# A change to a kernel

A Trainium2 kernel in raw Bass. Each change is traced through the code before it is run; then its result is given, and at the end why.

## The inputs

From the reference program:

~~~python
kernel_name = 'mk_adaln_ffn_d1_seqx_r8_1d7a0b'
~~~

The reference program's inputs, by name, type and shape:

~~~text
x: float32 [8, 128, 256]
cond_2048: float32 [8, 256]
L0_cond_Wq: float32 [128, 128]
L0_cond_Wo: float32 [128, 128]
L0_ffn_gate_w: float32 [32, 256]
L0_ffn_w1: float32 [32, 256, 176]
L0_ffn_w2: float32 [32, 176, 256]
L0_ffn_w3: float32 [32, 256, 176]
L0_ffn_sw1: float32 [256, 352]
L0_ffn_sw2: float32 [352, 256]
L0_ffn_sw3: float32 [256, 352]
~~~

## The kernel

This version passes the check below. Parts that the changes do not touch are left out, as marked.

~~~python
from contextlib import ExitStack
import concourse.bass as bass
from concourse import mybir
F32 = mybir.dt.float32
F32R = mybir.dt.float32r
I32 = mybir.dt.int32
U32 = mybir.dt.uint32
ALU = mybir.AluOpType
ACT = mybir.ActivationFunctionType
AX = mybir.AxisListType
P = 128
NB, D, T = 8, 128, 256
NH, DK = 8, 16
E, TOPK, CAP = 32, 6, 256
INTER, SI = 176, 352
TOK = NB * D
STEPS = NB * NH // 2
ROW = T + E + 1
TRASH = E * CAP
YROWS = TOK + CAP
DV = DK + 1
HL = 32 + NB
HEADW = 112
C_ID, C_UP = 0, 128
C_SEL = 256
C_IOTA = C_SEL + 4 * P
C_SPLIT = C_IOTA + E
C_TRASH = C_SPLIT + 2
C_DIAG = C_TRASH + 1
NCONST = C_DIAG + NB
def wait_apart(engine, signal, value, met, met_value):
    if not isinstance(value, int):
        register = engine.alloc_register()
        engine.reg_add(register, value, 0)
        value = register
    engine.wait_ge(met, met_value)
    engine.wait_ge(signal, value)
def build(nc, x, cond, wq, wo, gate_w, w1, w2, w3, sw1, sw2, sw3, cst, csti, out):
    ctx = ExitStack()
    with ctx:
        def sb(name, shape, dt=F32):
            return ctx.enter_context(nc.sbuf_tensor(name, shape, dt))
        def sem(name):
            return ctx.enter_context(nc.semaphore(name))
        rows_dram = nc.dram_tensor("expert_rows", [TRASH + P, ROW], F32).ap()
        y_dram = [nc.dram_tensor(f"y{i}", [YROWS, T], F32).ap() for i in range(2)]
        ps = ctx.enter_context(nc.psum_tensor("ps", [P, 8, 512], F32))
        X = sb("X", [P, NB, T])
        XFT = sb("XFT", [P, 2, TOK])
        SW13 = sb("SW13", [P, 2, 2, SI])
        SW2 = sb("SW2", [P, 3, T])
        RING = 4
        TAIL = INTER - HEADW
        W1 = [sb(f"W1_{i}", [P, 2, INTER + TAIL]) for i in range(RING)]
        W3 = [sb(f"W3_{i}", [P, 2, INTER]) for i in range(RING)]
        W2A = [sb(f"W2A_{i}", [HEADW, T]) for i in range(RING)]
        W2B = [sb(f"W2B_{i}", [INTER - HEADW, T]) for i in range(RING)]
        XB = [sb(f"XB{i}", [P, 2, ROW]) for i in range(RING)]
        C = sb("C", [P, NCONST])
        CI = sb("CI", [P, NB + 2], I32)
        IDENT = C[:, C_ID:C_ID + P]
        ZERO = sb("ZERO", [P, T])
        FILL = sb("FILL", [P, 2, ROW])
        s_w = sem("shared_weights_loaded")
        s_ew = [sem(f"expert_weights_loaded{i}") for i in range(RING)]
        s_xb = [sem(f"expert_rows_loaded{i}") for i in range(RING)]
        s_yzero = sem("y_zeroed")
        def load_expert(sp, e, m):
            w3e = w3[e].rearrange("(k p) n -> p k n", p=P)
            sp.dma_start(W1[m][:, :, 0:INTER], w1[e].rearrange("(k p) n -> p k n", p=P)).then_inc(s_ew[m], 16)
            sp.dma_start(W1[m][:, :, INTER:INTER + TAIL], w3e[:, :, HEADW:INTER]).then_inc(s_ew[m], 16)
            sp.dma_start(W3[m][:], w3e).then_inc(s_ew[m], 16)
            sp.dma_start(W2A[m][:], w2[e, 0:HEADW, :]).then_inc(s_ew[m], 16)
            sp.dma_start(W2B[m][:], w2[e, HEADW:INTER, :]).then_inc(s_ew[m], 16)
        def load_rows(sp, e, m):
            sp.dma_start(XB[m][:], rows_dram[bass.ds(e * CAP, CAP)].rearrange("(k p) c -> p k c", p=P)).then_inc(s_xb[m], 16)
        attention(nc, sb, sem, ps, x, cond, wq, wo, gate_w, sw1, sw2, sw3, cst, csti,
                  rows_dram, y_dram, X, XFT, SW13, SW2, C, CI, IDENT, ZERO, FILL, s_w, s_yzero,
                  load_expert, load_rows)
        experts(nc, sb, sem, ps, y_dram, X, XB, W1, W3, W2A, W2B, IDENT, s_ew, s_xb, s_yzero,
                load_expert, load_rows, out)
def attention(nc, sb, sem, ps, x, cond, wq, wo, gate_w, sw1, sw2, sw3, cst, csti,
              rows_dram, y_dram, X, XFT, SW13, SW2, C, CI, IDENT, ZERO, FILL, s_w, s_yzero,
              load_expert, load_rows):
    with ExitStack() as ctx:
        def sb(name, shape, dt=F32):
            return ctx.enter_context(nc.sbuf_tensor(name, shape, dt))
        MASKB = sb("MASKB", [P, NB, T])
        XM = sb("XM", [P, NB, T])
        XI = sb("XI", [P, NB, T])
        INVC = sb("INVC", [HL, T])
        INVD = sb("INVD", [HL, NB, T], F32R)
        XV = sb("XV", [P, T])
        COND = sb("COND", [HL, T])
        WQ = sb("WQ", [P, D])
        WO = sb("WO", [P, D])
        WOT = sb("WOT", [P, P])
        GW = sb("GW", [E, T])
        GWT = sb("GWT", [P, 2, E])
        MASKT = sb("MASKT", [P, 2, NB])
        WQT = sb("WQT", [P, D])
        WQR = sb("WQR", [P, 4, 2, 4, DK])
        SEL = sb("SEL", [8, 2, 2, P], F32R)
        UP = sb("UP", [P, P], F32R)
        MASKED = sb("MASKED", [NB, 1])
        XS = sb("XS", [P, HL])
        SV = sb("SV", [HL, 2, 4, 32], F32R)
        HI = sb("HI", [P, 2, T], F32R)
        QA = sb("QA", [P, 4, T], F32R)
        QB = sb("QB", [P, 4, T], F32R)
        VS = sb("VS", [P, 2, NH, DV])
        VP = sb("VP", [P, 2, NH, DV])
        EX = sb("EX", [P, 4, 2, 2, T])
        NEGMAX = sb("NEGMAX", [P, 2, 2])
        NM2 = sb("NM2", [P, 2, 2, 2])
        NMT = sb("NMT", [8, P], F32R)
        U = sb("U", [P, 2, T])
        RDEN = sb("RDEN", [P, 2 * NH, 1])
        CTX = sb("CTX", [P, 2, P])
        CTT = sb("CTT", [P, T])
        PAY = sb("PAY", [P, ROW])
        YT = sb("YT", [P, 2, P])
        LG = sb("LG", [P, E])
        TOP = sb("TOP", [P, 8])
        TOPI = sb("TOPI", [P, 8], U32)
        TOPF = sb("TOPF", [P, 8])
        NTOP = sb("NTOP", [P, 1])
        ESUM = sb("ESUM", [P, 1])
        RSUM = sb("RSUM", [P, 1])
        ES = sb("ES", [P, E])
        ONEH = sb("ONEH", [P, TOPK, E])
        PICK = sb("PICK", [P, TOPK, E])
        CHOSEN = sb("CHOSEN", [P, E], F32R)
        BEFORE = sb("BEFORE", [P, E], F32R)
        ONES = sb("ONES", [P, P], F32R)
        PLACE = sb("PLACE", [P, TOPK])
        FITS = sb("FITS", [P, TOPK])
        SLOTF = sb("SLOTF", [P, TOPK])
        SLOT = sb("SLOT", [P, TOPK], I32)
# ... lines 140 to 156 left out
        s_svl = sem("masked_v_split")
        s_cond = sem("condition_loaded")
        s_zero = sem("paddings_zeroed")
        s_vs = sem("v_staged")
        s_u = sem("pv_copied")
        s_ut = sem("pv_transposed")
        s_pj = sem("q_projected")
# ... lines 164 to 194 left out
        NG = 3
        GW_ = [min(P, SI - i * P) for i in range(NG)]
        CH = TOK // T
        SGS = [sb(f"SGS{i}", [P, T]) for i in range(2)]
        HS = sb("HS", [P, NG, T])
# ... lines 200 to 204 left out
        B_PO, B_PJ, B_NM, B_FIN = 4, 5, 6, 7
        def scores(t2):
            return ps[:, 2 * t2:2 * t2 + 2, :]
        block = ctx.enter_context(nc.Block())
        @block.sync
        def _(sp):
            sp.dma_start(WQ[:], wq).then_inc(s_wload, 16)
            sp.dma_start(C[:], cst).then_inc(s_wload, 16)
            sp.dma_start(X[:, 0, :], x[0]).then_inc(s_first, 16)
            sp.dma_start(MASKB[:, 0, :], cond[0:1, :].broadcast_to([P, T])).then_inc(s_first, 16)
            sp.dma_start(WO[:], wo).then_inc(s_wload, 16)
            sp.dma_start(GW[:], gate_w).then_inc(s_wload, 16)
            sp.wait_ge(s_zero, 1)
            for n in range(2):
                sp.dma_start(COND[32 * n:32 * n + NB, :], cond).then_inc(s_cond, 16)
            sp.dma_start(CI[:], csti).then_inc(s_wload, 16)
            sp.dma_start(X[:, 1:NB, :], x[1:NB].rearrange("b p t -> p b t")).then_inc(s_x0, 16)
            sp.dma_start(MASKB[:, 1:NB, :].rearrange("p b t -> p (b t)"),
                         cond.rearrange("(a b) t -> a (b t)", a=1)[:, T:NB * T].broadcast_to([P, (NB - 1) * T])).then_inc(s_mask, 16)
            sp.wait_ge(s_pre, 1)
            for k in range(2):
                sp.dma_start(rows_dram[0:TRASH].rearrange("(e k p) c -> k p e c", k=2, p=P)[k],
                             FILL[:, k:k + 1, :].broadcast_to([P, E, ROW])).then_inc(s_rowfill, 16)
            for y in y_dram:
                sp.dma_start(y.rearrange("(n p) t -> p n t", p=P),
                             ZERO[:].unsqueeze(1).broadcast_to([P, YROWS // P, T])).then_inc(s_yzero, 16)
            for i, w in enumerate((sw1, sw3)):
                sp.dma_start(SW13[:, :, i, :], w.rearrange("(k p) n -> p k n", p=P)).then_inc(s_w, 16)
            for i in range(3):
                k = min(P, SI - i * P)
                sp.dma_start(SW2[0:k, i, :], sw2[i * P:i * P + k, :]).then_inc(s_w, 16)
            for e in range(4):
                load_expert(sp, e, e)
            sp.wait_ge(s_scat, 16 * TOPK * NB)
            for e in range(4):
                load_rows(sp, e, e)
        @block.gpsimd
        def _(po):
            nc.gpsimd.memset(COND[:], 0.0).then_inc(s_zero, 1)
            order = [0]
            def link(ins):
                order[0] += 1
                ins.then_inc(s_pool, 1)
                po.wait_ge(s_pool, order[0])
            link(nc.gpsimd.memset(ZERO[:], 0.0))
            link(nc.gpsimd.memset(FILL[:], 0.0))
            po.wait_ge(s_wload, 80)
            nc.gpsimd.tensor_copy(FILL[:, :, ROW - 1], CI[:, NB:NB + 2].bitcast(F32)).then_inc(s_pre, 1)
            nc.gpsimd.memset(ONES[:].bitcast(F32), 1.0)
            nc.gpsimd.memset(BEFORE[:].bitcast(F32), 0.0)
            po.wait_ge(s_x0, 16)
            po.wait_ge(s_mask, 16)
            nc.gpsimd.tensor_tensor(XM[:, 1:NB, :], X[:, 1:NB, :], MASKB[:, 1:NB, :], ALU.mult).then_inc(s_xm, 1)
            po.wait_ge(s_eset, 1)
            def values(b, used):
                po.wait_ge(s_vs, b + 1)
                if used:
                    po.wait_ge(s_pv, 2 * b)
                nc.gpsimd.tensor_copy(VP[:, :, :, DK], MASKT[:, :, bass.ds(b, 1)].broadcast_to([P, 2, NH]))
                nc.gpsimd.tensor_copy(VP[:, :, :, 0:DK].rearrange("p k h d -> p (k h) d"),
                                      VS[:, :, :, 0:DK].rearrange("p k h d -> p (k h) d")).then_inc(s_ve, 1)
            values(0, False)
            po.wait_ge(s_xm0, 1)
            po.wait_ge(s_xm, 1)
            nc.gpsimd.tensor_tensor(XI[:], X[:], XM[:], ALU.subtract).then_inc(s_xi, 1)
            po.wait_ge(s_invc, 1)
            nc.gpsimd.tensor_tensor(INVD[:], INVC[:].unsqueeze(1).broadcast_to([HL, NB, T]),
                                    C[0:HL, C_DIAG:C_DIAG + NB].unsqueeze(2).broadcast_to([HL, NB, T]), ALU.mult).then_inc(s_invd, 1)
            po.wait_ge(s_rowfill, 32)
            def scatter(b, used):
                if used:
                    po.wait_ge(s_scat, 16 * TOPK * b)
                nc.gpsimd.tensor_copy(PAY[:, ROW - 1:ROW], CI[:, bass.ds(b, 1)].bitcast(F32)).then_inc(s_slot, 1)
                wait_apart(po, s_place, b + 1, s_rowfill, 32)
                nc.gpsimd.tensor_scalar(FITS[:], PLACE[:], float(CAP), None, ALU.is_lt).then_inc(s_slot, 1)
                nc.gpsimd.tensor_scalar(SLOTF[:], TOPF[:, 0:TOPK], float(CAP), C[:, C_TRASH:C_TRASH + 1],
                                        ALU.mult, ALU.subtract).then_inc(s_slot, 1)
                wait_apart(po, s_slot, 7 * b + 3, s_rowfill, 32)
                nc.gpsimd.tensor_tensor(SLOTF[:], SLOTF[:], PLACE[:], ALU.add).then_inc(s_slot, 1)
                wait_apart(po, s_slot, 7 * b + 4, s_rowfill, 32)
                nc.gpsimd.tensor_tensor(SLOTF[:], SLOTF[:], FITS[:], ALU.mult).then_inc(s_slot, 1)
                wait_apart(po, s_slot, 7 * b + 5, s_rowfill, 32)
                nc.gpsimd.tensor_scalar(SLOT[:], SLOTF[:], C[:, C_TRASH:C_TRASH + 1], None, ALU.add).then_inc(s_slot, 1)
                wait_apart(po, s_rs, b + 1, s_rowfill, 32)
                nc.gpsimd.tensor_scalar(PAY[:, T:T + E], ES[:], RSUM[:, 0:1], None, ALU.mult).then_inc(s_slot, 1)
                wait_apart(po, s_slot, 7 * b + 7, s_rowfill, 32)
                for k in range(TOPK):
                    po.indirect_dma_start(out=rows_dram, out_offset=bass.IndirectOffsetOnAxis(ap=SLOT[:, k:k + 1], axis=0),
                                          in_=PAY[:], in_offset=None).then_inc(s_scat, 16)
            values(1, True)
            values(2, True)
# ... lines 296 to 302 left out
            scatter(NB - 1, True)
            po.wait_ge(s_scat, 16 * TOPK * NB)
        @block.tensor
        def _(pe):
# ... lines 307 to 311 left out
            for k in range(2):
                nc.tensor.transpose(ps[:, B_PJ, 192 + k * NB:192 + (k + 1) * NB], COND[0:NB, k * P:(k + 1) * P],
                                    C[0:NB, C_ID:C_ID + NB])
            nc.tensor.transpose(ps[:, B_PJ, 256:256 + P], WO[:], IDENT).then_inc(s_tset, 1)
            def project(b, half):
                for i in range(2):
# ... lines 318 to 321 left out
            def project_v(b):
# ... lines 323 to 326 left out
                ins.then_inc(s_vp, 1)
            def score(b, j, free):
                if free:
                    pe.wait_ge(s_ex, 4 * b + j - 1)
# ... lines 331 to 364 left out
            def turn_max(b, j):
                pe.wait_ge(s_nm, 4 * b + j + 1)
                nc.tensor.transpose(ps[0:8, B_NM, 0:P], NM2[:].rearrange("p k r h -> p (k r h)"), IDENT).then_inc(s_nt, 1)
# ... lines 368 to 375 left out
            def turn_context(b):
                pe.wait_ge(s_ct, b + 1)
                for q in range(2):
                    ins = nc.tensor.transpose(ps[:, B_FIN, q * P:(q + 1) * P], CTX[:, q, :], IDENT)
                ins.then_inc(s_ctt, 1)
# ... lines 381 to 393 left out
            def count(b):
                pe.wait_ge(s_ch, b + 1)
                pe.wait_ge(s_y, b + 1)
                nc.tensor.matmul(ps[:, B_FIN, 0:E], UP[:], CHOSEN[:], start=True, stop=False)
                nc.tensor.matmul(ps[:, B_FIN, 0:E], ONES[:], BEFORE[:], start=False, stop=True).then_inc(s_ct2, 1)
            def step(b, j, has_prev, has_prev2, has_next, first=False):
                if j < 3:
                    score(b, j + 1, has_prev or j > 0)
                elif has_next:
                    score(b + 1, 0, True)
                shift(b, j)
                if j == 0 and has_prev2:
                    logits(b - 2)
                if j == 3 and has_prev:
                    turn_context(b - 1)
                if not has_prev and j == 1:
                    pe.wait_ge(s_xs, 1)
                    nc.tensor.matmul(ps[0:HL, B_FIN, 0:P], XS[:], WQT[:], start=True, stop=True).then_inc(s_svp, 1)
                if not has_prev and j == 2:
                    pe.wait_ge(s_svl, 1)
                    pe.wait_ge(s_invd, 1)
                if j == 2:
                    weigh(b, 0, has_prev)
                if j == 0 and has_prev:
                    weigh(b - 1, 1, True)
                if j == 0 and has_next:
                    pe.wait_ge(s_ab, 2 * b + 2)
                    project_v(b + 1)
                if j == 1:
                    if has_prev2:
                        count(b - 2)
                    if has_next:
                        pe.wait_ge(s_vs, b + 2)
                        project(b + 1, 0)
                if j == 2 and has_prev:
                    turn_sums(b - 1, has_prev2)
                if j == 3:
                    if has_next:
                        pe.wait_ge(s_ab, 2 * b + 3)
                        project(b + 1, 1)
                    if has_prev:
                        out_project(b - 1)
                if j < 3:
                    turn_max(b, j + 1)
                elif has_next:
                    turn_max(b + 1, 0)
# ... lines 440 to 510 left out
            def high(b, half, first=False):
                act.wait_ge(s_pj, 2 * b + 1 + half)
                if not first:
                    act.wait_ge(s_ab, 2 * b + half)
                nc.scalar.activation(HI[:].rearrange("p i t -> p (i t)"), ps[:, B_PJ, :], ACT.Copy).then_inc(s_hi, 1)
            def negmax(b, j):
                act.wait_ge(s_nt, 4 * b + j + 1)
                nc.scalar.activation(NMT[:], ps[0:8, B_NM, 0:P], ACT.Copy).then_inc(s_nc, 1)
# ... lines 519 to 524 left out
            def turned_x(b):
                act.wait_ge(s_vp, b)
                nc.scalar.activation(XV[:], XM[:, bass.ds(b, 1), :].rearrange("p a t -> p (a t)"), ACT.Copy).then_inc(s_xv, 1)
            def masked_sums():
                act.wait_ge(s_svp, 1)
                nc.scalar.activation(SV[:, :, :, 0:DK].rearrange("p g i d -> p (g i) d"),
                                     ps[0:HL, B_FIN, 0:P].rearrange("p (h d) -> p h d", h=NH), ACT.Copy).then_inc(s_sv, 1)
# ... lines 532 to 543 left out
            def keep_context(b):
                act.wait_ge(s_ctt, b + 1)
                nc.scalar.activation(CTT[:], ps[:, B_FIN, 0:T], ACT.Copy).then_inc(s_ctc, 1)
# ... lines 547 to 564 left out
            def step(b, j, has_prev, has_prev2, has_next, first=False):
                if j == 0 and has_next:
                    turned_x(b + 1)
                if j == 1 and has_next:
                    values(b + 1)
                if j == 3 and has_prev:
                    keep_context(b - 1)
                exps(b, j, has_prev)
                if j == 0 and has_prev:
                    keep_sums(b - 1, has_prev2)
                if j == 0 and has_prev2:
                    keep_logits(b - 2, not first)
                if j == 1 and has_next:
                    high(b + 1, 0)
                if j == 3 and has_next:
                    high(b + 1, 1)
                if j < 3:
                    negmax(b, j + 1)
                elif has_next:
                    negmax(b + 1, 0)
                if j == 0 and has_prev2:
                    router_exp(b - 2, not first)
                if j == 3 and has_prev:
                    keep_y(b - 1, has_prev2)
                if j == 1 and not has_prev:
                    masked_sums()
# ... lines 591 to 629 left out
        def _(dve):
            state = {"base": 0, "k": 0}
            def link(ins, apart=False):
                state["k"] += 1
                ins.then_inc(s_dve, 1)
                if apart:
                    wait_apart(dve, s_dve, state["base"] + state["k"], s_mask, 16)
                else:
                    dve.wait_ge(s_dve, state["base"] + state["k"])
# ... lines 639 to 685 left out
            def place(b):
# ... lines 687 to 689 left out
                nc.vector.tensor_tensor(BEFORE[:], BEFORE[:].bitcast(F32), CHOSEN[:].bitcast(F32), ALU.add)
                nc.vector.tensor_reduce(PLACE[:], PICK[:], AX.X, ALU.add).then_inc(s_place, 1)
                dve.wait_ge(s_es, b + 1)
                nc.vector.reciprocal(RSUM[:], ESUM[:]).then_inc(s_rs, 1)
            def x_sums():
                dve.wait_ge(s_xi, 1)
                link(nc.vector.tensor_reduce(XS[:, 0:NB], XI[:], AX.X, ALU.add))
                nc.vector.tensor_copy(XS[:, 32:HL], XS[:, 0:NB]).then_inc(s_xs, 1)
            def low_sums():
                dve.wait_ge(s_sv, 1)
                low = SV[32:HL, :, :, 0:DK].rearrange("p g i d -> p (g i) d")
                nc.vector.tensor_tensor(low, ps[32:HL, B_FIN, 0:P].rearrange("p (h d) -> p h d", h=NH), low.bitcast(F32),
                                        ALU.subtract).then_inc(s_svl, 1)
            def step(b, j, has_prev, has_prev2, has_next, first=False):
                if j < 3:
                    negmax(b, j + 1, True)
                elif has_next:
                    negmax(b + 1, 0, True)
                if j == 0 and not has_prev:
                    x_sums()
                if j == 1 and not has_prev:
                    low_sums()
                if j == 0 and has_prev2:
                    choose(b - 2, not first)
                if j == 1 and has_prev2:
                    place(b - 2)
                if j == 1 and has_next:
                    operands(b + 1, 0, True)
                if j == 2 and has_prev:
                    context(b - 1, has_prev2)
                if j == 3 and has_next:
                    operands(b + 1, 1, True)
# ... lines 722 to 726 left out
            nc.vector.tensor_copy(SV[0:NB, :, :, DK:DV].rearrange("p g i d -> p (g i) d"),
                                  MASKED[:].unsqueeze(1).broadcast_to([NB, NH, 1])).then_inc(s_invc, 1)
            operands(0, 0, False)
            operands(0, 1, False)
# ... lines 731 to 746 left out
            def shared_hidden(c, i):
                t = NG * c + i
                dve.wait_ge(s_ssg, t + 1)
                if c and i == 0:
                    dve.wait_ge(s_sdn, c)
                nc.vector.tensor_tensor(HS[0:GW_[i], i, :], SGS[t % 2][0:GW_[i], :], ps[0:GW_[i], 2 * (t % 2) + 1, 0:T],
                                        ALU.mult).then_inc(s_hs, 1)
            def shared_add(c):
                dve.wait_ge(s_sdn, c + 1)
                xc = X[:, 2 * c:2 * c + 2, :]
                nc.vector.tensor_tensor(xc, xc, ps[:, B_PJ, :].rearrange("p (s t) -> p s t", s=2), ALU.add).then_inc(s_res, 1)
            choose(NB - 2, True)
            shared_hidden(0, 0)
# ... lines 760 to 774 left out
                shared_hidden(3, i)
            shared_add(3)
PER_BATCH = 14
def experts(nc, sb, sem, ps, y_dram, X, XB, W1, W3, W2A, W2B, IDENT, s_ew, s_xb, s_yzero,
            load_expert, load_rows, out):
    TAIL = INTER - HEADW
    with ExitStack() as ctx:
        def sb(name, shape, dt=F32):
            return ctx.enter_context(nc.sbuf_tensor(name, shape, dt))
        RING = len(W1)
        META = [sb(f"META{i}", [P, 2, 2]) for i in range(RING)]
        XT = [sb(f"XT{i}", [P, 2, CAP]) for i in range(2)]
        SG = [sb(f"SG{i}", [P, 2, CAP]) for i in range(2)]
        HA = [sb(f"HA{i}", [P, CAP]) for i in range(2)]
        HB = [sb(f"HB{i}", [TAIL, CAP]) for i in range(2)]
        O = [sb(f"O{i}", [P, 2, T]) for i in range(RING)]
        YS = sb("YS", [P, 2, NB, T])
        s_tr = sem("rows_transposed")
        s_xt = sem("xt_ready")
        s_meta = sem("meta_ready")
        s_up = sem("up_ready")
        s_sg = sem("silu_ready")
        s_h = sem("h_ready")
        s_dn = sem("down_ready")
        s_o = sem("weighted_ready")
        s_acc = [sem(f"results_added{i}") for i in range(2)]
        s_yl = sem("y_loaded")
        s_fin = sem("final_ready")
        s_final_chain = sem("y_halves_added")
        s_out = sem("stored")
        B_UP, B_T, B_DN = 0, 4, 6
        block = ctx.enter_context(nc.Block())
        @block.sync
        def _(sp):
            with sp.Fori(0, (E - 4) // 4) as i:
                for m in range(4):
                    sp.wait_ge(s_meta, 4 * i + m + 1)
                    sp.wait_ge(s_tr, 4 * i + m + 1)
                    load_rows(sp, 4 * i + m + 4, m)
                    sp.wait_ge(s_dn, 4 * i + m + 1)
                    load_expert(sp, 4 * i + m + 4, m)
            for par in range(2):
                sp.wait_ge(s_acc[par], 16 * E)
            for n in range(2):
                sp.dma_start(YS[:, n], y_dram[n][0:TOK].rearrange("(b p) t -> p b t", p=P)).then_inc(s_yl, 16)
            for n in range(2):
                sp.wait_ge(s_fin, n + 1)
                h = NB // 2
                sp.dma_start(out[n * h:(n + 1) * h].rearrange("b p t -> p b t"), X[:, n * h:(n + 1) * h, :]).then_inc(s_out, 16)
            sp.wait_ge(s_out, 32)
        @block.gpsimd
        def _(po):
            po.wait_ge(s_yzero, 32)
            def add(e, m, par, used):
                if used:
                    wait_apart(po, s_acc[par], 16 * (e - m) + 32 * (m // 2), s_yzero, 32)
                wait_apart(po, s_o, e + 1, s_yzero, 32)
                for k in range(2):
                    po.indirect_dma_start(out=y_dram[par], out_offset=bass.IndirectOffsetOnAxis(
                        ap=META[m][:, k, 1:2].bitcast(I32), axis=0), in_=O[m][:, k, :], in_offset=None,
                        compute_op=ALU.add).then_inc(s_acc[par], 16)
            for e in range(4):
                add(e, e, e % 2, e >= 2)
            with po.Fori(1, E // 4) as i:
                for m in range(4):
                    add(4 * i + m, m, m % 2, True)
            for par in range(2):
                po.wait_ge(s_acc[par], 16 * E)
        @block.tensor
        def _(pe):
            def turn(e, m, free):
                pe.wait_ge(s_xb[m], 16 * (e // 4) + 16 if isinstance(e, int) else (e - m) * 4 + 16)
                if free:
                    pe.wait_ge(s_xt, e - 1)
                for st in range(2):
                    for k in range(2):
                        ins = nc.tensor.transpose(ps[:, B_T + m % 2, k * CAP + st * P:k * CAP + (st + 1) * P],
                                                  XB[m][:, st, k * P:(k + 1) * P], IDENT)
                ins.then_inc(s_tr, 1)
            def up(e, m, free):
                pe.wait_ge(s_ew[m], 80 * (e // 4) + 80 if isinstance(e, int) else (e - m) * 20 + 80)
                pe.wait_ge(s_xt, e + 1)
                if free:
                    pe.wait_ge(s_h, e - 1)
                b0 = B_UP + 2 * (m % 2)
                for lhs, dst in ((lambda k: W1[m][:, k, 0:P], ps[:, b0, 0:CAP]),
                                 (lambda k: W1[m][:, k, HEADW:INTER + TAIL], ps[:, b0, CAP:2 * CAP]),
                                 (lambda k: W3[m][:, k, 0:P], ps[:, b0 + 1, 0:CAP])):
                    for k in range(2):
                        ins = nc.tensor.matmul(dst, lhs(k), XT[m % 2][:, k, :], start=(k == 0), stop=(k == 1))
                ins.then_inc(s_up, 1)
            def down(e, m, free):
                pe.wait_ge(s_h, e + 1)
                if free:
                    pe.wait_ge(s_o, e - 1)
                for st in range(2):
                    cols = slice(st * P, (st + 1) * P)
                    dst = ps[:, B_DN + m % 2, st * T:(st + 1) * T]
                    nc.tensor.matmul(dst, HA[m % 2][0:HEADW, cols], W2A[m][:], start=True, stop=False)
                    ins = nc.tensor.matmul(dst, HB[m % 2][:, cols], W2B[m][:], start=False, stop=True)
                ins.then_inc(s_dn, 1)
            turn(0, 0, False)
            turn(1, 1, False)
            up(0, 0, False)
            turn(2, 2, True)
            up(1, 1, False)
            down(0, 0, False)
            turn(3, 3, True)
            up(2, 2, True)
            down(1, 1, False)
            with pe.Fori(0, (E - 4) // 4) as i:
                for m in range(4):
                    turn(4 * i + m + 4, m, True)
                    up(4 * i + m + 3, (m + 3) % 4, True)
                    down(4 * i + m + 2, (m + 2) % 4, True)
            up(E - 1, 3, True)
            down(E - 2, 2, True)
            down(E - 1, 3, True)
        @block.scalar
        def _(act):
            def rows(e, m, used):
                act.wait_ge(s_tr, e + 1)
                if used:
                    act.wait_ge(s_up, e - 1)
                nc.scalar.activation(XT[m % 2][:].rearrange("p k n -> p (k n)"), ps[:, B_T + m % 2, :], ACT.Copy).then_inc(s_xt, 1)
            def silu(e, m, used):
                act.wait_ge(s_up, e + 1)
                if used:
                    act.wait_ge(s_h, e - 1)
                nc.scalar.activation(SG[m % 2][:].rearrange("p k n -> p (k n)"), ps[:, B_UP + 2 * (m % 2), :], ACT.Silu).then_inc(s_sg, 1)
            rows(0, 0, False)
            rows(1, 1, False)
            silu(0, 0, False)
            rows(2, 2, True)
            silu(1, 1, False)
            rows(3, 3, True)
            silu(2, 2, True)
            with act.Fori(0, (E - 4) // 4) as i:
                for m in range(4):
                    rows(4 * i + m + 4, m, True)
                    silu(4 * i + m + 3, (m + 3) % 4, True)
            silu(E - 1, 3, True)
        @block.vector
        def _(dve):
            def meta(e, m, used):
                dve.wait_ge(s_xb[m], 16 * (e // 4) + 16 if isinstance(e, int) else (e - m) * 4 + 16)
                if used:
                    dve.wait_ge(s_acc[m % 2], 16 * (e - m) - 32 + 32 * (m // 2))
                nc.vector.tensor_copy(META[m][:, :, 1:2], XB[m][:, :, ROW - 1:ROW])
                nc.vector.tensor_copy(META[m][:, :, 0:1], XB[m][:, :, bass.ds(e + T, 1)]).then_inc(s_meta, 1)
            def hidden(e, m):
                dve.wait_ge(s_sg, e + 1)
                b0 = B_UP + 2 * (m % 2)
                nc.vector.tensor_tensor(HA[m % 2][:], SG[m % 2][:, 0, :], ps[:, b0 + 1, 0:CAP], ALU.mult)
                nc.vector.tensor_tensor(HB[m % 2][:], SG[m % 2][0:TAIL, 1, :], ps[64:64 + TAIL, b0, CAP:2 * CAP],
                                        ALU.mult).then_inc(s_h, 1)
            def weighted(e, m):
                dve.wait_ge(s_dn, e + 1)
                dve.wait_ge(s_meta, e + 1)
                for st in range(2):
                    ins = nc.vector.tensor_scalar(O[m][:, st, :], ps[:, B_DN + m % 2, st * T:(st + 1) * T],
                                                  META[m][:, st, 0:1], None, ALU.mult)
                ins.then_inc(s_o, 1)
            meta(0, 0, False)
            meta(1, 1, False)
            hidden(0, 0)
            meta(2, 2, False)
            hidden(1, 1)
            weighted(0, 0)
            meta(3, 3, False)
            hidden(2, 2)
            weighted(1, 1)
            with dve.Fori(0, (E - 4) // 4) as i:
                for m in range(4):
                    hidden(4 * i + m + 3, (m + 3) % 4)
                    weighted(4 * i + m + 2, (m + 2) % 4)
                    meta(4 * i + m + 4, m, True)
            hidden(E - 1, 3)
            weighted(E - 2, 2)
            weighted(E - 1, 3)
            dve.wait_ge(s_yl, 32)
            h = NB // 2
            for n in range(2):
                half = slice(n * h, (n + 1) * h)
                nc.vector.tensor_tensor(YS[:, 0, half, :], YS[:, 0, half, :], YS[:, 1, half, :], ALU.add).then_inc(s_final_chain, 1)
                dve.wait_ge(s_final_chain, n + 1)
                nc.vector.tensor_tensor(X[:, half, :], X[:, half, :], YS[:, 0, half, :], ALU.add).then_inc(s_fin, 1)
_INS = ["x", "cond_2048", "L0_cond_Wq", "L0_cond_Wo", "L0_ffn_gate_w", "L0_ffn_w1", "L0_ffn_w2", "L0_ffn_w3",
        "L0_ffn_sw1", "L0_ffn_sw2", "L0_ffn_sw3"]
# ... lines 964 to 970 left out
        for part in range(2):
# ... lines 972 to 982 left out
def kernel(**inputs):
# ... lines 984 to 990 left out
    for name, a in zip(_INS + ["constants", "token_numbers"], given):
        arrays[f"in_{name}"] = a
        args.append(nc.dram_tensor(f"in_{name}", a.shape, _mybir.dt.from_np(a.dtype), kind="ExternalInput").ap())
    out = nc.dram_tensor("out_0", (NB, D, T), _mybir.dt.float32, kind="ExternalOutput").ap()
# ... lines 995 to 998 left out
~~~

## The check

Each version is built for the chip and then run in the instruction-level simulator with its race detector on. The run must end, and the outputs must be finite and agree with the reference within bounds. A version can fail by a data race, a semaphore race, a deadlock, NaN or inf, wrong values, a read of memory that it has not written, or a refusal by the build. The simulator fills memory that was never written with NaN and refuses most reads of bytes that still belong to an earlier tile.

## Change 1, to the kernel above

~~~diff
--- before.py
+++ after.py
@@ -51,10 +51,8 @@
         SW2 = sb("SW2", [P, 3, T])
         RING = 4
         TAIL = INTER - HEADW
-        W1 = [sb(f"W1_{i}", [P, 2, INTER + TAIL]) for i in range(RING)]
-        W3 = [sb(f"W3_{i}", [P, 2, INTER]) for i in range(RING)]
-        W2A = [sb(f"W2A_{i}", [HEADW, T]) for i in range(RING)]
-        W2B = [sb(f"W2B_{i}", [INTER - HEADW, T]) for i in range(RING)]
+        WU = [sb(f"WU_{i}", [P, 2, 2 * INTER]) for i in range(RING)]
+        W2 = [sb(f"W2_{i}", [P, 2, T]) for i in range(RING)]
         XB = [sb(f"XB{i}", [P, 2, ROW]) for i in range(RING)]
         C = sb("C", [P, NCONST])
         CI = sb("CI", [P, NB + 2], I32)
@@ -67,20 +65,20 @@
         s_yzero = sem("y_zeroed")
         def load_expert(sp, e, m):
             w3e = w3[e].rearrange("(k p) n -> p k n", p=P)
-            sp.dma_start(W1[m][:, :, 0:INTER], w1[e].rearrange("(k p) n -> p k n", p=P)).then_inc(s_ew[m], 16)
-            sp.dma_start(W1[m][:, :, INTER:INTER + TAIL], w3e[:, :, HEADW:INTER]).then_inc(s_ew[m], 16)
-            sp.dma_start(W3[m][:], w3e).then_inc(s_ew[m], 16)
-            sp.dma_start(W2A[m][:], w2[e, 0:HEADW, :]).then_inc(s_ew[m], 16)
-            sp.dma_start(W2B[m][:], w2[e, HEADW:INTER, :]).then_inc(s_ew[m], 16)
+            sp.dma_start(WU[m][:, :, 0:INTER], w1[e].rearrange("(k p) n -> p k n", p=P)).then_inc(s_ew[m], 16)
+            sp.dma_start(WU[m][:, :, INTER:INTER + TAIL], w3e[:, :, HEADW:INTER]).then_inc(s_ew[m], 16)
+            sp.dma_start(WU[m][:, :, INTER + TAIL:2 * INTER], w3e[:, :, 0:HEADW]).then_inc(s_ew[m], 16)
+            sp.dma_start(W2[m][0:HEADW, 0, :], w2[e, 0:HEADW, :]).then_inc(s_ew[m], 16)
+            sp.dma_start(W2[m][:, 1, :], w2[e, HEADW:INTER, :].unsqueeze(0).broadcast_to([2, TAIL, T])).then_inc(s_ew[m], 16)
         def load_rows(sp, e, m):
             sp.dma_start(XB[m][:], rows_dram[bass.ds(e * CAP, CAP)].rearrange("(k p) c -> p k c", p=P)).then_inc(s_xb[m], 16)
         attention(nc, sb, sem, ps, x, cond, wq, wo, gate_w, sw1, sw2, sw3, cst, csti,
-                  rows_dram, y_dram, X, XFT, SW13, SW2, C, CI, IDENT, ZERO, FILL, s_w, s_yzero,
+                  rows_dram, y_dram, X, XFT, SW13, SW2, C, CI, IDENT, ZERO, FILL, W2, s_w, s_yzero,
                   load_expert, load_rows)
-        experts(nc, sb, sem, ps, y_dram, X, XB, W1, W3, W2A, W2B, IDENT, s_ew, s_xb, s_yzero,
+        experts(nc, sb, sem, ps, y_dram, X, XB, WU, W2, IDENT, s_ew, s_xb, s_yzero,
                 load_expert, load_rows, out)
 def attention(nc, sb, sem, ps, x, cond, wq, wo, gate_w, sw1, sw2, sw3, cst, csti,
-              rows_dram, y_dram, X, XFT, SW13, SW2, C, CI, IDENT, ZERO, FILL, s_w, s_yzero,
+              rows_dram, y_dram, X, XFT, SW13, SW2, C, CI, IDENT, ZERO, FILL, W2, s_w, s_yzero,
               load_expert, load_rows):
     with ExitStack() as ctx:
         def sb(name, shape, dt=F32):
@@ -157,6 +155,7 @@
         s_svl = sem("masked_v_split")
         s_cond = sem("condition_loaded")
         s_zero = sem("paddings_zeroed")
+        s_w2zero = sem("expert_paddings_zeroed")
         s_vs = sem("v_staged")
         s_u = sem("pv_copied")
         s_ut = sem("pv_transposed")
@@ -233,6 +232,7 @@
             for i in range(3):
                 k = min(P, SI - i * P)
                 sp.dma_start(SW2[0:k, i, :], sw2[i * P:i * P + k, :]).then_inc(s_w, 16)
+            sp.wait_ge(s_w2zero, 1)
             for e in range(4):
                 load_expert(sp, e, e)
             sp.wait_ge(s_scat, 16 * TOPK * NB)
@@ -241,6 +241,9 @@
         @block.gpsimd
         def _(po):
             nc.gpsimd.memset(COND[:], 0.0).then_inc(s_zero, 1)
+            for m in range(len(W2)):
+                ins = nc.gpsimd.memset(W2[m][:, 0, :], 0.0)
+            ins.then_inc(s_w2zero, 1)
             order = [0]
             def link(ins):
                 order[0] += 1
@@ -775,34 +778,67 @@
                 shared_hidden(3, i)
             shared_add(3)
 PER_BATCH = 14
-def experts(nc, sb, sem, ps, y_dram, X, XB, W1, W3, W2A, W2B, IDENT, s_ew, s_xb, s_yzero,
-            load_expert, load_rows, out):
+def experts(nc, sb, sem, ps, y_dram, X, XB, WU, W2, IDENT, s_ew, s_xb, s_yzero, load_expert, load_rows, out):
     TAIL = INTER - HEADW
+    POOLW = INTER + TAIL
     with ExitStack() as ctx:
         def sb(name, shape, dt=F32):
             return ctx.enter_context(nc.sbuf_tensor(name, shape, dt))
-        RING = len(W1)
+        RING = len(WU)
         META = [sb(f"META{i}", [P, 2, 2]) for i in range(RING)]
-        XT = [sb(f"XT{i}", [P, 2, CAP]) for i in range(2)]
+        O = [sb(f"O{i}", [P, 2, T]) for i in range(RING)]
+        XTH = [sb(f"XTH{i}", [P, 2, CAP], F32R) for i in range(2)]
+        XTL = [sb(f"XTL{i}", [P, 2, CAP], F32R) for i in range(2)]
+        WUH = [sb(f"WUH{i}", [P, 2, 2 * INTER], F32R) for i in range(2)]
+        WUL = [sb(f"WUL{i}", [P, 2, 2 * INTER], F32R) for i in range(2)]
+        W2H = [sb(f"W2H{i}", [P, 2, T], F32R) for i in range(2)]
+        W2L = [sb(f"W2L{i}", [P, 2, T], F32R) for i in range(2)]
         SG = [sb(f"SG{i}", [P, 2, CAP]) for i in range(2)]
-        HA = [sb(f"HA{i}", [P, CAP]) for i in range(2)]
+        HA = [sb(f"HA{i}", [HEADW, CAP]) for i in range(2)]
+        HAH = [sb(f"HAH{i}", [HEADW, CAP], F32R) for i in range(2)]
+        HAL = [sb(f"HAL{i}", [HEADW, CAP], F32R) for i in range(2)]
         HB = [sb(f"HB{i}", [TAIL, CAP]) for i in range(2)]
-        O = [sb(f"O{i}", [P, 2, T]) for i in range(RING)]
+        HBS = [sb(f"HBS{i}", [P, CAP], F32R) for i in range(2)]
         YS = sb("YS", [P, 2, NB, T])
         s_tr = sem("rows_transposed")
-        s_xt = sem("xt_ready")
+        s_xh = sem("xt_high_ready")
+        s_xl = sem("xt_low_ready")
+        s_wh = sem("up_weights_high_ready")
+        s_wlp = sem("up_weights_low_ready_pool")
+        s_wld = sem("up_weights_low_ready_vector")
+        s_w2h = sem("down_weights_high_ready")
+        s_w2l = sem("down_weights_low_ready")
         s_meta = sem("meta_ready")
         s_up = sem("up_ready")
         s_sg = sem("silu_ready")
         s_h = sem("h_ready")
+        s_hh = sem("h_high_ready")
+        s_hl = sem("h_low_ready")
         s_dn = sem("down_ready")
-        s_o = sem("weighted_ready")
+        s_oa = sem("first_half_weighted")
+        s_ob = sem("second_half_weighted")
         s_acc = [sem(f"results_added{i}") for i in range(2)]
         s_yl = sem("y_loaded")
         s_fin = sem("final_ready")
         s_final_chain = sem("y_halves_added")
         s_out = sem("stored")
         B_UP, B_T, B_DN = 0, 4, 6
+        def late(e, n):
+            return not isinstance(e, int) or e >= n
+        def loads(e, m, per):
+            return per * (e // 4) + per if isinstance(e, int) else (e - m) * (per // 4) + per
+        def pipeline(engine, step):
+            for x in range(4):
+                step(x, x)
+            with engine.Fori(0, (E - 4) // 4) as i:
+                for m in range(4):
+                    step(4 * i + m + 4, m)
+            for x in range(E, E + 3):
+                step(x, x % 4)
+        def at(part, x, m, behind):
+            e = x - behind
+            if not isinstance(x, int) or 0 <= e < E:
+                part(e, (m - behind) % 4)
         block = ctx.enter_context(nc.Block())
         @block.sync
         def _(sp):
@@ -811,7 +847,9 @@
                     sp.wait_ge(s_meta, 4 * i + m + 1)
                     sp.wait_ge(s_tr, 4 * i + m + 1)
                     load_rows(sp, 4 * i + m + 4, m)
-                    sp.wait_ge(s_dn, 4 * i + m + 1)
+                    sp.wait_ge(s_wlp, 4 * i + m + 1)
+                    sp.wait_ge(s_wld, 4 * i + m + 1)
+                    sp.wait_ge(s_w2l, 4 * i + m + 1)
                     load_expert(sp, 4 * i + m + 4, m)
             for par in range(2):
                 sp.wait_ge(s_acc[par], 16 * E)
@@ -825,133 +863,157 @@
         @block.gpsimd
         def _(po):
             po.wait_ge(s_yzero, 32)
-            def add(e, m, par, used):
-                if used:
-                    wait_apart(po, s_acc[par], 16 * (e - m) + 32 * (m // 2), s_yzero, 32)
-                wait_apart(po, s_o, e + 1, s_yzero, 32)
+            def add(e, m):
+                if late(e, 2):
+                    wait_apart(po, s_acc[m % 2], (16 * (e - m) if late(e, 4) else 0) + 32 * (m // 2), s_yzero, 32)
+                wait_apart(po, s_oa, e + 1, s_yzero, 32)
+                wait_apart(po, s_ob, e + 1, s_yzero, 32)
                 for k in range(2):
-                    po.indirect_dma_start(out=y_dram[par], out_offset=bass.IndirectOffsetOnAxis(
+                    po.indirect_dma_start(out=y_dram[m % 2], out_offset=bass.IndirectOffsetOnAxis(
                         ap=META[m][:, k, 1:2].bitcast(I32), axis=0), in_=O[m][:, k, :], in_offset=None,
-                        compute_op=ALU.add).then_inc(s_acc[par], 16)
-            for e in range(4):
-                add(e, e, e % 2, e >= 2)
-            with po.Fori(1, E // 4) as i:
-                for m in range(4):
-                    add(4 * i + m, m, m % 2, True)
+                        compute_op=ALU.add).then_inc(s_acc[m % 2], 16)
+            def low_weights(e, m):
+                wait_apart(po, s_wh, e + 1, s_yzero, 32)
+                nc.gpsimd.tensor_tensor(WUL[m % 2][:, :, 0:POOLW], WU[m][:, :, 0:POOLW], WUH[m % 2][:, :, 0:POOLW].bitcast(F32),
+                                        ALU.subtract).then_inc(s_wlp, 1)
+            def step(x, m):
+                at(add, x, m, 3)
+                at(low_weights, x, m, 0)
+            pipeline(po, step)
             for par in range(2):
                 po.wait_ge(s_acc[par], 16 * E)
         @block.tensor
         def _(pe):
-            def turn(e, m, free):
-                pe.wait_ge(s_xb[m], 16 * (e // 4) + 16 if isinstance(e, int) else (e - m) * 4 + 16)
-                if free:
-                    pe.wait_ge(s_xt, e - 1)
+            def turn(e, m):
+                pe.wait_ge(s_xb[m], loads(e, m, 16))
+                if late(e, 2):
+                    pe.wait_ge(s_xl, e - 1)
                 for st in range(2):
                     for k in range(2):
                         ins = nc.tensor.transpose(ps[:, B_T + m % 2, k * CAP + st * P:k * CAP + (st + 1) * P],
                                                   XB[m][:, st, k * P:(k + 1) * P], IDENT)
                 ins.then_inc(s_tr, 1)
-            def up(e, m, free):
-                pe.wait_ge(s_ew[m], 80 * (e // 4) + 80 if isinstance(e, int) else (e - m) * 20 + 80)
-                pe.wait_ge(s_xt, e + 1)
-                if free:
+            def up(e, m):
+                n = m % 2
+                pe.wait_ge(s_xl, e + 1)
+                pe.wait_ge(s_wlp, e + 1)
+                pe.wait_ge(s_wld, e + 1)
+                if late(e, 2):
                     pe.wait_ge(s_h, e - 1)
-                b0 = B_UP + 2 * (m % 2)
-                for lhs, dst in ((lambda k: W1[m][:, k, 0:P], ps[:, b0, 0:CAP]),
-                                 (lambda k: W1[m][:, k, HEADW:INTER + TAIL], ps[:, b0, CAP:2 * CAP]),
-                                 (lambda k: W3[m][:, k, 0:P], ps[:, b0 + 1, 0:CAP])):
+                b0 = B_UP + 2 * n
+                for a, b, dst in ((0, P, ps[:, b0, 0:CAP]), (HEADW, INTER + TAIL, ps[:, b0, CAP:2 * CAP]),
+                                  (INTER + TAIL, 2 * INTER, ps[0:HEADW, b0 + 1, 0:CAP])):
                     for k in range(2):
-                        ins = nc.tensor.matmul(dst, lhs(k), XT[m % 2][:, k, :], start=(k == 0), stop=(k == 1))
+                        for w, xt in ((WUH, XTH), (WUH, XTL), (WUL, XTH)):
+                            ins = nc.tensor.matmul(dst, w[n][:, k, a:b], xt[n][:, k, :],
+                                                   start=(k == 0 and w is WUH and xt is XTH), stop=(k == 1 and w is WUL))
                 ins.then_inc(s_up, 1)
-            def down(e, m, free):
-                pe.wait_ge(s_h, e + 1)
-                if free:
-                    pe.wait_ge(s_o, e - 1)
+            def down(e, m):
+                n = m % 2
+                pe.wait_ge(s_hl, e + 1)
+                pe.wait_ge(s_w2l, e + 1)
+                if late(e, 2):
+                    pe.wait_ge(s_oa, e - 1)
+                    pe.wait_ge(s_ob, e - 1)
                 for st in range(2):
                     cols = slice(st * P, (st + 1) * P)
-                    dst = ps[:, B_DN + m % 2, st * T:(st + 1) * T]
-                    nc.tensor.matmul(dst, HA[m % 2][0:HEADW, cols], W2A[m][:], start=True, stop=False)
-                    ins = nc.tensor.matmul(dst, HB[m % 2][:, cols], W2B[m][:], start=False, stop=True)
+                    dst = ps[:, B_DN + n, st * T:(st + 1) * T]
+                    nc.tensor.matmul(dst, HAH[n][:, cols], W2H[n][0:HEADW, 0, :], start=True, stop=False)
+                    nc.tensor.matmul(dst, HAH[n][:, cols], W2L[n][0:HEADW, 0, :], start=False, stop=False)
+                    nc.tensor.matmul(dst, HAL[n][:, cols], W2H[n][0:HEADW, 0, :], start=False, stop=False)
+                    nc.tensor.matmul(dst, HBS[n][:, cols], W2H[n][:, 1, :], start=False, stop=False)
+                    ins = nc.tensor.matmul(dst, HBS[n][:, cols], W2L[n][:, 1, :], start=False, stop=True)
                 ins.then_inc(s_dn, 1)
-            turn(0, 0, False)
-            turn(1, 1, False)
-            up(0, 0, False)
-            turn(2, 2, True)
-            up(1, 1, False)
-            down(0, 0, False)
-            turn(3, 3, True)
-            up(2, 2, True)
-            down(1, 1, False)
-            with pe.Fori(0, (E - 4) // 4) as i:
-                for m in range(4):
-                    turn(4 * i + m + 4, m, True)
-                    up(4 * i + m + 3, (m + 3) % 4, True)
-                    down(4 * i + m + 2, (m + 2) % 4, True)
-            up(E - 1, 3, True)
-            down(E - 2, 2, True)
-            down(E - 1, 3, True)
+            def step(x, m):
+                at(turn, x, m, 0)
+                at(up, x, m, 1)
+                at(down, x, m, 2)
+            pipeline(pe, step)
         @block.scalar
         def _(act):
-            def rows(e, m, used):
+            def high_rows(e, m):
                 act.wait_ge(s_tr, e + 1)
-                if used:
+                if late(e, 2):
                     act.wait_ge(s_up, e - 1)
-                nc.scalar.activation(XT[m % 2][:].rearrange("p k n -> p (k n)"), ps[:, B_T + m % 2, :], ACT.Copy).then_inc(s_xt, 1)
-            def silu(e, m, used):
+                nc.scalar.activation(XTH[m % 2][:].rearrange("p k n -> p (k n)"), ps[:, B_T + m % 2, :], ACT.Copy).then_inc(s_xh, 1)
+            def high_up(e, m):
+                act.wait_ge(s_ew[m], loads(e, m, 80))
+                if late(e, 2):
+                    act.wait_ge(s_up, e - 1)
+                nc.scalar.activation(WUH[m % 2][:].rearrange("p k n -> p (k n)"), WU[m][:].rearrange("p k n -> p (k n)"),
+                                     ACT.Copy).then_inc(s_wh, 1)
+            def high_down(e, m):
+                if late(e, 2):
+                    act.wait_ge(s_dn, e - 1)
+                act.wait_ge(s_ew[m], loads(e, m, 80))
+                nc.scalar.activation(W2H[m % 2][:].rearrange("p k n -> p (k n)"), W2[m][:].rearrange("p k n -> p (k n)"),
+                                     ACT.Copy).then_inc(s_w2h, 1)
+            def silu(e, m):
                 act.wait_ge(s_up, e + 1)
-                if used:
+                if late(e, 2):
                     act.wait_ge(s_h, e - 1)
                 nc.scalar.activation(SG[m % 2][:].rearrange("p k n -> p (k n)"), ps[:, B_UP + 2 * (m % 2), :], ACT.Silu).then_inc(s_sg, 1)
-            rows(0, 0, False)
-            rows(1, 1, False)
-            silu(0, 0, False)
-            rows(2, 2, True)
-            silu(1, 1, False)
-            rows(3, 3, True)
-            silu(2, 2, True)
-            with act.Fori(0, (E - 4) // 4) as i:
-                for m in range(4):
-                    rows(4 * i + m + 4, m, True)
-                    silu(4 * i + m + 3, (m + 3) % 4, True)
-            silu(E - 1, 3, True)
+            def high_hidden(e, m):
+                act.wait_ge(s_h, e + 1)
+                if late(e, 2):
+                    act.wait_ge(s_dn, e - 1)
+                nc.scalar.activation(HAH[m % 2][:], HA[m % 2][:], ACT.Copy)
+                nc.scalar.activation(HBS[m % 2][0:TAIL, :], HB[m % 2][:], ACT.Copy).then_inc(s_hh, 1)
+            def weighted(e, m):
+                act.wait_ge(s_meta, e + 1)
+                act.wait_ge(s_dn, e + 1)
+                nc.scalar.activation(O[m][:, 1, :], ps[:, B_DN + m % 2, T:2 * T], ACT.Copy, scale=META[m][:, 1, 0:1]).then_inc(s_ob, 1)
+            def step(x, m):
+                at(high_hidden, x, m, 2)
+                at(high_rows, x, m, 0)
+                at(weighted, x, m, 3)
+                at(high_up, x, m, 0)
+                at(high_down, x, m, 1)
+                at(silu, x, m, 1)
+            pipeline(act, step)
         @block.vector
         def _(dve):
-            def meta(e, m, used):
-                dve.wait_ge(s_xb[m], 16 * (e // 4) + 16 if isinstance(e, int) else (e - m) * 4 + 16)
-                if used:
+            def meta(e, m):
+                dve.wait_ge(s_xb[m], loads(e, m, 16))
+                if late(e, 4):
                     dve.wait_ge(s_acc[m % 2], 16 * (e - m) - 32 + 32 * (m // 2))
                 nc.vector.tensor_copy(META[m][:, :, 1:2], XB[m][:, :, ROW - 1:ROW])
                 nc.vector.tensor_copy(META[m][:, :, 0:1], XB[m][:, :, bass.ds(e + T, 1)]).then_inc(s_meta, 1)
+            def low_rows(e, m):
+                dve.wait_ge(s_xh, e + 1)
+                nc.vector.tensor_tensor(XTL[m % 2][:].rearrange("p k n -> p (k n)"), ps[:, B_T + m % 2, :],
+                                        XTH[m % 2][:].rearrange("p k n -> p (k n)").bitcast(F32), ALU.subtract).then_inc(s_xl, 1)
+            def low_up(e, m):
+                dve.wait_ge(s_wh, e + 1)
+                nc.vector.tensor_tensor(WUL[m % 2][:, :, POOLW:2 * INTER], WU[m][:, :, POOLW:2 * INTER],
+                                        WUH[m % 2][:, :, POOLW:2 * INTER].bitcast(F32), ALU.subtract).then_inc(s_wld, 1)
+            def low_down(e, m):
+                dve.wait_ge(s_w2h, e + 1)
+                nc.vector.tensor_tensor(W2L[m % 2][:], W2[m][:], W2H[m % 2][:].bitcast(F32), ALU.subtract).then_inc(s_w2l, 1)
             def hidden(e, m):
                 dve.wait_ge(s_sg, e + 1)
                 b0 = B_UP + 2 * (m % 2)
-                nc.vector.tensor_tensor(HA[m % 2][:], SG[m % 2][:, 0, :], ps[:, b0 + 1, 0:CAP], ALU.mult)
+                nc.vector.tensor_tensor(HA[m % 2][:], SG[m % 2][0:HEADW, 0, :], ps[0:HEADW, b0 + 1, 0:CAP], ALU.mult)
                 nc.vector.tensor_tensor(HB[m % 2][:], SG[m % 2][0:TAIL, 1, :], ps[64:64 + TAIL, b0, CAP:2 * CAP],
                                         ALU.mult).then_inc(s_h, 1)
+            def low_hidden(e, m):
+                dve.wait_ge(s_hh, e + 1)
+                nc.vector.tensor_tensor(HAL[m % 2][:], HA[m % 2][:], HAH[m % 2][:].bitcast(F32), ALU.subtract)
+                nc.vector.tensor_tensor(HBS[m % 2][TAIL:2 * TAIL, :], HB[m % 2][:], HBS[m % 2][0:TAIL, :].bitcast(F32),
+                                        ALU.subtract).then_inc(s_hl, 1)
             def weighted(e, m):
+                dve.wait_ge(s_meta, e + 1)
                 dve.wait_ge(s_dn, e + 1)
-                dve.wait_ge(s_meta, e + 1)
-                for st in range(2):
-                    ins = nc.vector.tensor_scalar(O[m][:, st, :], ps[:, B_DN + m % 2, st * T:(st + 1) * T],
-                                                  META[m][:, st, 0:1], None, ALU.mult)
-                ins.then_inc(s_o, 1)
-            meta(0, 0, False)
-            meta(1, 1, False)
-            hidden(0, 0)
-            meta(2, 2, False)
-            hidden(1, 1)
-            weighted(0, 0)
-            meta(3, 3, False)
-            hidden(2, 2)
-            weighted(1, 1)
-            with dve.Fori(0, (E - 4) // 4) as i:
-                for m in range(4):
-                    hidden(4 * i + m + 3, (m + 3) % 4)
-                    weighted(4 * i + m + 2, (m + 2) % 4)
-                    meta(4 * i + m + 4, m, True)
-            hidden(E - 1, 3)
-            weighted(E - 2, 2)
-            weighted(E - 1, 3)
+                nc.vector.tensor_scalar(O[m][:, 0, :], ps[:, B_DN + m % 2, 0:T], META[m][:, 0, 0:1], None, ALU.mult).then_inc(s_oa, 1)
+            def step(x, m):
+                at(low_hidden, x, m, 2)
+                at(low_rows, x, m, 0)
+                at(weighted, x, m, 3)
+                at(meta, x, m, 0)
+                at(low_down, x, m, 1)
+                at(low_up, x, m, 0)
+                at(hidden, x, m, 1)
+            pipeline(dve, step)
             dve.wait_ge(s_yl, 32)
             h = NB // 2
             for n in range(2):
~~~

### Trace

1. Hunks in order.
   - Buffers: W1/W3/W2A/W2B become WU `[P,2,352]` and W2 `[P,2,256]`, ring of 4.
   - `load_expert`: still five DMAs on `s_ew[m]`; the last one broadcasts its source.
   - `attention`: takes W2; adds `s_w2zero`, a sync wait and four Pool memsets.
   - `experts` buffers: XTH/XTL, WUH/WUL, W2H/W2L, HA, HAH/HAL, HBS, and new semaphores.
   - Helpers: `late`, `loads`, `pipeline`, `at`.
   - Sync: WU and W2 reuse is gated by `s_wlp`, `s_wld`, `s_w2l`.
   - Pool: `add` waits on `s_oa` and `s_ob`; `low_weights` is new.
   - PE: three-term `up`, five-matmul `down`.
   - ScalarE: high parts and half of `weighted`. VectorE: low parts and the other half.

2. Loads. WU columns are 0:176 from w1, 176:240 from w3 112:176, and 240:352 from w3 0:112. That covers all 352 columns on 128 partitions. Five increments of 16 give 80, which matches `loads(e, m, 80)`: for e=4, m=0 it is 4*20+80=160.

3. W2 slot 0 gets rows 0:112 by DMA. `high_down` reads all 128 rows, so who writes rows 112:128? `memset(W2[m][:, 0, :], 0.0)` does, for all four m. The increment sits on the last memset. Could core skew leave an earlier memset unfinished? The Trainium skill's GPSIMD reference says an instruction completes when all eight cores are done. Each core works in order through its own share, so the fourth completion implies the first three. `sp.wait_ge(s_w2zero, 1)` precedes the DMA, and `s_ew` carries the order to ScalarE.

4. W2 slot 1: the destination is `[128, 256]` and the source `[2, 64, 256]` with step 0 in front. Both have 32768 elements, and row p takes source row p mod 64, which is the wanted duplicate. The shapes differ in rank. Printed DMAs elsewhere keep equal ranks, and no printed line shows whether the builder pairs by element count. This stays an open build risk. A repeating source is itself permitted.

5. Space. The ring goes from 21504 to 19456 bytes per partition. `experts` holds O 8192, XTH/XTL 8192, WUH/WUL 11264, W2H/W2L 8192, SG 4096, HA 2048, HAH/HAL 4096, HB 2048, HBS 2048, YS 16384 and META 64, about 65 KiB. With globals near 60 KiB this is far below the limit.

6. Pipeline ranges. Prologue x=0..3, Fori 7 trips giving x=4..31, then x=32,33,34. `at` filters integers to 0 <= e < 32. For behind=3, e=0 falls at x=3, e=1..28 in the loop, and e=29,30,31 at the tail: 32 in total. Inside the loop `late` is always true. The smallest e is 1 in `add`, which waits `s_acc[1]` >= 0 and is harmless.

7. `s_acc` values. add(2): 32, from add(0). add(3): 32. add(4): 64, from adds 0 and 2. add(31), m=3: 16*28+32=480, from fifteen odd adds. Each add begins only after all earlier ones on its semaphore landed, so no partial fill can satisfy a wait. meta(4): 64-32=32, so add(0) landed. meta(6): 64, so add(2) landed. META and O reuse follows: ScalarE's `weighted(4)` waits `s_meta` >= 5, which passes through meta(4) and hence add(0).

8. Weights at e=2. `high_up` waits `s_up` >= 1, so up(0) is done with WUH[0] and WUL[0]. Pool and VectorE write WUL[0] after `s_wh` >= 3 and inherit that. Their columns 0:240 and 240:352 are disjoint. Load 4 into WU[0] waits `s_wlp`, `s_wld` >= 1; both followed `high_up(0)`. W2[0] waits `s_w2l` >= 1, which followed `high_down(0)`. W2H[0] rewritten for e=2 waits `s_dn` >= 1.

9. Rows. `turn(2)` rewrites bank 4 after `s_xl` >= 1; low_rows(0) had waited for `s_xh`, so both readers are finished. `high_rows(2)` waits `s_up` >= 1, protecting XTH, and XTL through `s_xh`.

10. Hidden. HA comes from VectorE, and `low_hidden` reads it on VectorE again. Is that read-after-write ordered? `s_h` goes to ScalarE and returns as `s_hh`, so it is. hidden(2), at step 3, follows low_hidden(0) at step 2, which already saw `s_hh`, so ScalarE has read HA[0] and HB[0]. The HBS upper half is written after `s_hh` >= e+1, behind `s_dn` >= e-1. The inputs HB and HBS[0:64] both start at partition 0, so no cross-quadrant SBUF pair arises.

11. Arithmetic. `up` sums WUH·XTH, WUH·XTL and WUL·XTH, starting only at k=0's first term. Groups in one bank run one after another, so a later `start` clears bits of a finished group. `down` gives the high and low terms for 112 rows. For the tail, HBS stacks high on rows 0:64 and low on 64:128 against duplicated W2, so all four products appear. Dropped terms are low times low. `ps[0:112, b0+1]` is both written and read at 112 rows.

12. Deadlock, middle step x=8. DVE low_hidden(6) needs ScalarE high_hidden(6), needing hidden(6) from step 7, which needs silu(6) and up(6), also step 7. up(6) needs low_weights(6), `low_up(6)` and low_rows(6) from step 6. PE turn(8) needs low_rows(6) and load_rows(8), which needs meta(4). weighted(5) needs down(5), PE step 7, needing low_hidden(5), DVE step 7, and low_down(5), step 6. meta(8) needs add(4), Pool step 7, needing weighted(4) on both engines, step 7. load_expert(8) needs low_down(4), step 5. Every need points to an earlier step or earlier in the same one. At the tail, x=34 runs only weighted(31) and add(31).

13. PSUM banks across engines. up(e+1) and silu(e) use opposite parities, as do turn(e+1) and low_rows(e). `weighted` differs: ScalarE reads `ps[:, B_DN + m % 2, T:2 * T]` and VectorE reads `ps[:, B_DN + m % 2, 0:T]`, each after `s_dn` >= e+1 and with no order between them. For e=0 both read bank 6, disjoint columns. The Trainium skill's PSUM page reports a collision on silicon even for two reads. Bytes do not overlap and neither access writes, so a race detector working on conflicting accesses sees nothing; one modelling bank collisions would report it. PE's rewrite waits both `s_oa` and `s_ob`.

14. Legality. Pool touches only SBUF in `low_weights`. F32R outputs come from ScalarE, VectorE and Pool, and Pool already writes INVD as F32R. `ACT.Copy` with a `[P,1]` scale is a form ScalarE takes. `wait_apart` takes 16 loop registers on Pool here against 8 before; whether that exceeds a limit is not visible.

15. Weighing. Ordering, counts, coverage and algebra close. What remains is the unordered ScalarE and VectorE read of one bank, then the DMA rank mismatch and the register count. The riskiest new access for values is the 128-row read of W2 slot 0, closed by `sp.wait_ge(s_w2zero, 1)`. The forecast is a pass, with a bank-conflict report as the main alternative.

Verdict before the run: it passes the check (chance of passing: 68 in 100).

### Result

The version failed with a data race.

~~~text
PsumBankConflict: PSUM bank conflict (core 0): DVE READ(ps) and the earlier Activation READ(ps) both use PSUM bank 6, partitions 0-31, and nothing orders them: the earlier instruction is Activation instruction #186 and engine DVE is only synchronized with Activation instructions through #185.
Prior Instruction I-2554 : ACT Activation wait:S[down_ready]>=1 out=[dt.float32@O0_set+256:[[512, 128], [1, 256]]] in=[dt.float32@ps_set+3328:[[4096, 128], [1, 256]], 0, dt.float32@META0_set+2:[[4, 128], [1, 1]], 0] func=ActivationFunctionType.Copy  update:S[second_half_weighted]++1
Current Instruction I-2739 : DVE TensorScalarPtr wait:S[down_ready]>=1 out=[dt.float32@O0_set:[[512, 128], [1, 256]]] in=[dt.float32@ps_set+3072:[[4096, 128], [1, 256]], dt.float32@META0_set:[[4, 128], [1, 1]]] op0=AluOpType.mult reverse0=False op1=AluOpType.bypass reverse1=False apply_transpose=False is_tensor_scalar_addr=False is_scalar_tensor_tensor=False is_tensor_tensor_scan=False negate_second_output=False  update:S[first_half_weighted]++1
~~~

## Trying a fix

Step 13 found this: for e=0 Activation I-2554 reads bank 6 columns 256:512, DVE I-2739 columns 0:256, both after `down_ready` >= 1 only. VectorE knows ScalarE through #185, not #186. Waiting on `s_ob` in VectorE's `weighted` supplies the missing order.

~~~diff
--- before.py
+++ after.py
@@ -1005,4 +1005,5 @@
                 dve.wait_ge(s_meta, e + 1)
                 dve.wait_ge(s_dn, e + 1)
+                dve.wait_ge(s_ob, e + 1)
                 nc.vector.tensor_scalar(O[m][:, 0, :], ps[:, B_DN + m % 2, 0:T], META[m][:, 0, 0:1], None, ALU.mult).then_inc(s_oa, 1)
             def step(x, m):
~~~

VectorE reads the bank only once ScalarE's read for the same expert has completed. ScalarE's `weighted(x-3)` follows `high_hidden(x-2)` and `high_rows(x)`, which need only VectorE work from earlier steps, so no cycle arises. `s_ob` rises once per expert in ScalarE order, so e+1 is exact. The other shared banks are already ordered through `s_xh` and `s_sg`. A later numerical or loop fault is the remaining risk. Chance of passing: 88 in 100.

The patched version passed the check.

The run confirms that the wait on `s_ob` cures the conflict; it was not run on a chip. It gives up the overlap of the two reads of one expert and keeps the split. Two statements are too narrow. Both reads also follow a `s_meta` wait, as in `act.wait_ge(s_meta, e + 1)`. `high_rows(x)` also needs PE's `turn(x)` of the same step, through `act.wait_ge(s_tr, e + 1)`, and once `late(e, 2)` holds `high_rows` and `high_hidden` wait for PE work of earlier steps through `s_up` and `s_dn`; there is still no cycle.

## Why change 1 failed

The deciding rule is in the message and in the Trainium skill's PSUM page: two engines may not access one bank and quadrant together, reads included. Before the change VectorE alone read both halves, in its in-order queue, and `s_o` released the bank to PE.

A chip would be harmed when the reads overlap: the PSUM page reports `PSUM_COLLISION`, status 1004 and mostly wrong read data. This kernel on a chip: not run.

The trace in hindsight. Step 13 found the unordered pair and left open whether the detector models bank collisions. Step 15 forecast a pass, and that forecast was wrong. The stated check names a data race without limiting it to overlapping bytes, and the run reported the PSUM bank conflict as one. With the PSUM page's rule covering reads against reads, the unordered pair should have decided the forecast.

Steps 4 and 14 left the broadcast DMA's rank and Pool's registers open as risks. The patched version keeps that DMA and the same Pool waits and passes, so neither was a fault. The failing version itself reached the run, so neither stopped its build.

To carry over. When two of the engines TensorE, ScalarE and VectorE work on one PSUM tile, map each access to its bank and 32-partition quadrants. Where two engines share a bank and a quadrant, find the wait that orders them. Disjoint columns and read-only access do not remove the need for it.
